# Splitting the first layer norm's normalisation across VectorE, GpSimd and ScalarE, with one readiness semaphore per engine

A Trainium2 kernel in raw Bass, reviewed for correctness before it was run.

## The reference

~~~python
import numpy as np
import jax
import jax.numpy as jnp
def _softmax(x, axis=-1):
    return jax.nn.softmax(x, axis=axis)
def _gelu(x):
    return jax.nn.gelu(x, approximate=True)
def _silu(x):
    return jax.nn.silu(x)
def _sigmoid(x):
    return jax.nn.sigmoid(x)
def _layernorm(x, axis=-1, eps=1e-05):
    m = jnp.mean(x, axis=axis, keepdims=True)
    v = jnp.var(x, axis=axis, keepdims=True)
    return (x - m) / jnp.sqrt(v + eps)
def _scatter_add(tgt, idx, src, axis=0):
    return tgt.at[idx].add(src)
def _segment_sum(src, seg, n):
    return jax.ops.segment_sum(src, seg, n)
kernel_name = 'mk_gnn_preln_d2_gnn_r8_fe1c5e'
def setup_inputs(seed: int=0):
    np.random.seed(seed)
    _w = jnp.asarray
    def _rec_inputs():
        import jax
        import jax.numpy as jnp
        _gk = jax.random.key(seed)
        x = -0.0003713 + 1 * jax.random.normal(jax.random.fold_in(_gk, 1), (6250, 128), jnp.float32)
        _s = jax.random.randint(jax.random.fold_in(_gk, 2), (100000,), 0, 6250, jnp.int32)
        _d = jax.random.randint(jax.random.fold_in(_gk, 3), (100000,), 0, 6250, jnp.int32)
        _loop = jnp.arange(6250, dtype=jnp.int32)
        src = jnp.concatenate([_s, _d, _loop])
        dst = jnp.concatenate([_d, _s, _loop])
        _o = jnp.argsort(dst, stable=True)
        src = src[_o]
        dst = dst[_o]
        edge_attr_128 = 9.41057e-06 + 1 * jax.random.normal(jax.random.fold_in(_gk, 13), (206250, 128), jnp.float32)
        return (x, src, dst, edge_attr_128)
    x, src, dst, edge_attr_128 = _rec_inputs()
    def _L0_gnn_setup():
        import jax, jax.numpy as jnp
        import numpy as np
        N_NODES = 12500
        N_EDGES = 200000
        D_IN = 128
        D_OUT = 128
        BN_EPS = 1e-05
        key = jax.random.key(seed)
        ks = jax.random.split(key, 6)
        X = jax.random.normal(ks[0], (N_NODES, D_IN), dtype=jnp.float32)
        W = jax.random.normal(ks[1], (D_OUT, D_IN), dtype=jnp.float32) * (1.0 / np.sqrt(D_IN))
        b = jax.random.normal(ks[2], (D_OUT,), dtype=jnp.float32) * 0.01
        gamma = jnp.ones((D_OUT,), dtype=jnp.float32)
        beta = jnp.zeros((D_OUT,), dtype=jnp.float32)
        src = jax.random.randint(ks[3], (N_EDGES,), 0, N_NODES, dtype=jnp.int64 if jax.config.read('jax_enable_x64') else jnp.int32)
        dst = jax.random.randint(ks[4], (N_EDGES,), 0, N_NODES, dtype=jnp.int64 if jax.config.read('jax_enable_x64') else jnp.int32)
        return {'X': X, 'W': W, 'b': b, 'gamma': gamma, 'beta': beta, 'src': src, 'dst': dst}
    _L0_gnn_all = _L0_gnn_setup()
    _L0_gnn_in = {k: v for k, v in _L0_gnn_all.items() if k in ('W', 'b', 'gamma', 'beta')}
    del _L0_gnn_all
    def _L1_gnn_setup():
        import jax, jax.numpy as jnp
        import numpy as np
        N_NODES = 12500
        N_EDGES = 200000
        N_GRAPHS = 64
        D_X = 128
        D_E = 128
        D_U = 128
        HIDDEN = 128
        OUT = 128
        IN_SIZE = D_X + D_E + D_U
        key = jax.random.key(seed)
        ks = jax.random.split(key, 10)
        x = jax.random.normal(ks[0], (N_NODES, D_X), dtype=jnp.float32)
        edge_index = jax.random.randint(ks[1], (2, N_EDGES), 0, N_NODES, dtype=jnp.int64)
        edge_attr = jax.random.normal(ks[2], (N_EDGES, D_E), dtype=jnp.float32)
        u = jax.random.normal(ks[3], (N_GRAPHS, D_U), dtype=jnp.float32)
        batch = jnp.sort(jax.random.randint(ks[4], (N_NODES,), 0, N_GRAPHS, dtype=jnp.int64))
        W1 = jax.random.normal(ks[5], (IN_SIZE, HIDDEN), dtype=jnp.float32) * (1.0 / np.sqrt(IN_SIZE))
        b1 = jnp.zeros((HIDDEN,), dtype=jnp.float32)
        W2 = jax.random.normal(ks[6], (HIDDEN, HIDDEN), dtype=jnp.float32) * (1.0 / np.sqrt(HIDDEN))
        b2 = jnp.zeros((HIDDEN,), dtype=jnp.float32)
        W3 = jax.random.normal(ks[7], (HIDDEN, OUT), dtype=jnp.float32) * (1.0 / np.sqrt(HIDDEN))
        b3 = jnp.zeros((OUT,), dtype=jnp.float32)
        return {'x': x, 'edge_index': edge_index, 'edge_attr': edge_attr, 'u': u, 'batch': batch, 'W1': W1, 'b1': b1, 'W2': W2, 'b2': b2, 'W3': W3, 'b3': b3}
    _L1_gnn_all = _L1_gnn_setup()
    _L1_gnn_in = {k: v for k, v in _L1_gnn_all.items() if k in ('u', 'W1', 'b1', 'W2', 'b2', 'W3', 'b3')}
    del _L1_gnn_all
    return {'x': x, 'src': src, 'dst': dst, 'edge_attr_128': edge_attr_128, 'L0_gnn_W': _L0_gnn_in['W'], 'L0_gnn_b': _L0_gnn_in['b'], 'L0_gnn_gamma': _L0_gnn_in['gamma'], 'L0_gnn_beta': _L0_gnn_in['beta'], 'L1_gnn_u': _L1_gnn_in['u'], 'L1_gnn_W1': _L1_gnn_in['W1'], 'L1_gnn_b1': _L1_gnn_in['b1'], 'L1_gnn_W2': _L1_gnn_in['W2'], 'L1_gnn_b2': _L1_gnn_in['b2'], 'L1_gnn_W3': _L1_gnn_in['W3'], 'L1_gnn_b3': _L1_gnn_in['b3']}
def reference(x, src, dst, edge_attr_128, L0_gnn_W, L0_gnn_b, L0_gnn_gamma, L0_gnn_beta, L1_gnn_u, L1_gnn_W1, L1_gnn_b1, L1_gnn_W2, L1_gnn_b2, L1_gnn_W3, L1_gnn_b3):
    import jax
    import jax.numpy as jnp
    def _L0_gnn_ref(X, W, b, gamma, beta, src, dst):
        import jax, jax.numpy as jnp
        import numpy as np
        N_NODES = 12500
        N_EDGES = 200000
        D_IN = 128
        D_OUT = 128
        BN_EPS = 1e-05
        H = X @ W.T + b
        mu = jnp.mean(H, axis=0)
        var = jnp.mean(jnp.square(H - mu), axis=0)
        H = (H - mu) * jax.lax.rsqrt(var + BN_EPS) * gamma + beta
        n = X.shape[0]
        ones = jnp.ones(dst.shape, dtype=H.dtype)
        deg_hat = 1.0 + jax.ops.segment_sum(ones, dst, num_segments=n)
        dinv = jax.lax.rsqrt(deg_hat)
        norm = dinv[src] * dinv[dst]
        msg = H[src] * norm[:, None]
        out = jax.ops.segment_sum(msg, dst, num_segments=n)
        out = out + H * (dinv * dinv)[:, None]
        return jax.nn.relu(out)
    def _L1_gnn_ref(x, edge_index, edge_attr, u, batch, W1, b1, W2, b2, W3, b3):
        import jax, jax.numpy as jnp
        import numpy as np
        N_NODES = 12500
        N_EDGES = 200000
        N_GRAPHS = 64
        D_X = 128
        D_E = 128
        D_U = 128
        HIDDEN = 128
        OUT = 128
        IN_SIZE = D_X + D_E + D_U
        edge_dst = edge_index[1]
        agg = jax.ops.segment_sum(edge_attr, edge_dst, num_segments=x.shape[0])
        model_in = jnp.concatenate([x, agg, u[batch]], axis=1)
        h = jax.nn.relu(model_in @ W1 + b1)
        h = jax.nn.relu(h @ W2 + b2)
        return h @ W3 + b3
    edge_index = jnp.stack([src, dst])
    batch0 = jnp.zeros((6250,), jnp.int32)
    h = jnp.maximum(_layernorm(x, axis=-1), 0.0)
    x = x + _L0_gnn_ref(h, L0_gnn_W, L0_gnn_b, L0_gnn_gamma, L0_gnn_beta, src, dst)
    h = jnp.maximum(_layernorm(x, axis=-1), 0.0)
    x = x + _L1_gnn_ref(h, edge_index, edge_attr_128, L1_gnn_u, batch0, L1_gnn_W1, L1_gnn_b1, L1_gnn_W2, L1_gnn_b2, L1_gnn_W3, L1_gnn_b3)
    return x
_drawn_inputs = setup_inputs
def setup_inputs(seed=0):
    import zlib
    import numpy as np
    out = dict(_drawn_inputs(seed))
    spreads = {'L0_gnn_gamma': (1.0, 0.6),
     'L0_gnn_beta': (0.0, 0.1),
     'L1_gnn_b1': (0.0, 0.345),
     'L1_gnn_b2': (0.0, 0.1),
     'L1_gnn_b3': (0.0, 0.1)}
    factors = {'L0_gnn_b': 8.0}
    for name, (base, spread) in spreads.items():
        noise = np.random.default_rng([zlib.crc32(name.encode()), seed]).standard_normal(out[name].shape)
        drawn = base * np.exp(spread * noise) if base else spread * noise
        out[name] = jnp.asarray(drawn.astype(out[name].dtype))
    for name, factor in factors.items():
        out[name] = (out[name] * factor).astype(out[name].dtype)
    return out
~~~

## The kernel before

This version passed the check below.

Parts that the change does not touch are left out, as marked.

~~~python
import math
from contextlib import ExitStack
import concourse.bass as bass
from concourse import mybir
F32 = mybir.dt.float32
BF16 = mybir.dt.bfloat16
F16 = mybir.dt.float16
I32 = mybir.dt.int32
I16 = mybir.dt.int16
ALU = mybir.AluOpType
ACT = mybir.ActivationFunctionType
AX = mybir.AxisListType
P = 128
GT = 5
GE = GT * P
CG = 4
CT = CG * GT
W = 32
WT = 6
CP = CT * WT
WC = 96
R = 3
WN = 3
TS = 80
SPARES = 16
EPS = 1e-5
NOWHERE = 20000.0
DB = 9
def gnn_kernel(nc, x, src, dst, edge_attr, w_gcn, b_gcn, gamma, beta, u, w1, b1, w2, b2, w3, b3, out):
    N, D = x.shape
    E = src.shape[0]
    NC = 512
    BC = NC // P
    NB = -(-N // P)
    CHUNKS = -(-NB // BC)
    FB = N // P
    TAILN = N - FB * P
    S = -(-E // (R * CT * P))
    STEPS = S
    GB = S * CG
    CC = R * S
    KC = R * S
    FULL = E // GE
    AW = N + WC
    KEYS = NB * WN
    MAIN = TS * (STEPS - 1)
    TILES = MAIN + SPARES
    MC = -(-MAIN // P)
    GC = -(-N // (WN * P))
    DEGS = GC * WN
    assert D == P and FULL == R * GB - 2 and E % GE and GB <= P and KEYS <= 256
    assert FB == NB - 1 == (CHUNKS - 1) * BC and AW >= NB * P and CC % DB == 2 * S % DB == 0 and N < NOWHERE / 2
    assert MC <= GC and MAIN * WN <= N and MC <= GC and DEGS >= NB
    OVER = (FULL + 1) * GE - E
    def width(c):
        return min(BC, NB - c * BC)
    src_padded = nc.dram_tensor("src_padded", (E + P,), I32, kind="Internal").ap()
    src_elements = src_padded.rearrange("(e a) -> e a", a=1)
    SRC_ROW = 1650
# ... lines 60 to 63 left out
    with ExitStack() as ctx:
        def sb(name, shape, dt=F32, scope=ctx):
            return scope.enter_context(nc.sbuf_tensor(name, shape, dt))
        def bank(name, shape, scope):
            return scope.enter_context(nc.psum_tensor(name, shape, F32))
        def sem(name, scope):
            return scope.enter_context(nc.semaphore(name))
        def chained(v, steps):
            count = [0]
            def link(ins):
                count[0] += 1
                ins.then_inc(steps, 1)
                v.wait_ge(steps, count[0])
            return link
        src_copied = sem("src_copied", ctx)
        dinv = sb("dinv", [P, NB])
# ... lines 80 to 98 left out
        UNSCALE = size[:, 1:2]
        def layer_norm_stats(v, link, stats, mean, var, rstd, shift, var_ready, root_ready, norm_ready, meanwhile=None):
            m0, m1, s0, s1 = stats[:, :, 1], stats[:, :, 4], stats[:, :, 2], stats[:, :, 5]
            v.tensor_tensor(mean[:], m0, m1, ALU.add)
            v.tensor_tensor(shift[:], m0, m1, ALU.subtract)
            link(v.tensor_tensor(rstd[:], s0, s1, ALU.add))
            v.tensor_scalar(mean[:], mean[:], 0.5, None, ALU.mult)
            link(v.scalar_tensor_tensor(out=shift[:], in0=shift[:], scalar=0.25, in1=shift[:],
                                        op0=ALU.mult, op1=ALU.mult))
            v.scalar_tensor_tensor(out=var[:], in0=rstd[:], scalar=1.0 / P, in1=shift[:],
                                   op0=ALU.mult, op1=ALU.add).then_inc(var_ready, 1)
            if meanwhile:
                meanwhile()
            v.wait_ge(root_ready, 1)
            link(v.reciprocal(rstd[:], rstd[:]))
            v.scalar_tensor_tensor(out=shift[:], in0=mean[:], scalar=-1.0, in1=rstd[:],
                                   op0=ALU.mult, op1=ALU.mult).then_inc(norm_ready, 1)
        iota_key = sb("iota_key", [P, KEYS, 2], F16)
# ... lines 117 to 143 left out
        FAR = 1000.0
        SPLIT = 11
        def flat(tile):
            return tile[:].rearrange("p g t -> p (g t)")
        def find_scale(v, link):
            v.scalar_tensor_tensor(out=size[:, 0:1], in0=GAMMA, scalar=-1.0, in1=GAMMA, op0=ALU.mult, op1=ALU.max)
# ... lines 150 to 216 left out
        h_t = acc[:, 0, 0:NB * P]
        xs = acc[:, 1, 0:NB * P].rearrange("p (b f) -> p b f", f=P)
        degree = ExitStack()
        HOTS = 4
# ... lines 221 to 233 left out
        BATCHES = CC // DB
# ... lines 235 to 247 left out
        def make_low(v, r):
            whole = [CP, P, S]
            return v.tensor_tensor(low_hot[r][:], node_low[:, r * S:(r + 1) * S].unsqueeze(1).to_broadcast(whole),
                                   iota_node[:], ALU.is_equal)
        def make_blocks(v, r):
            whole = [CP, NB, S]
            return v.tensor_tensor(block_hot[:, r], node_block[:, r * S:(r + 1) * S].unsqueeze(1).to_broadcast(whole),
                                   iota_node[:, 0:NB, :], ALU.is_equal)
        def weigh_blocks(v, r):
# ... lines 257 to 276 left out
        with ExitStack() as scope:
# ... lines 278 to 280 left out
            HELD_H = 4
            h_ring = sb("h_ring", [P, HELD_H, BC, P], scope=scope)
            minus_lim = sb("minus_lim", [GB, R], scope=scope)
            ht_ring = sb("ht_ring", [P, 2, NC], scope=scope)
            wg_t = sb("wg_t", [P, P], scope=scope)
            w_raw = sb("w_raw", [P, P], scope=scope)
            stats = sb("stats", [P, NB, 6], scope=scope)
            mean, var, rstd, shift = (sb(n, [P, NB], scope=scope) for n in ("mean", "var", "rstd", "shift"))
            bstats = sb("bstats", [P, CHUNKS, 6], scope=scope)
            tile_min = sb("tile_min", [GB, R, GT], scope=scope)
# ... lines 291 to 298 left out
            by_count = sb("by_count", [GB, R, WT, CG, GT], scope=scope)
            chunk_row = sb("chunk_row", [1, 2, KC], scope=scope)
            slot_row = sb("slot_row", [1, P], scope=scope)
            deg_row = sb("deg_row", [1, CP], scope=scope)
            ones_row = sb("ones_row", [1, P], scope=scope)
            start_all = sb("start_all", [P, R, S], scope=scope)
            turn = [bank(f"turn{k}", [P, 8, P], scope) for k in range(2)]
            ps_turn = [turn[k][:, 0:BC, :].rearrange("p b f -> p (b f)") for k in range(2)]
            ps_lin = [turn[k][:, BC:2 * BC, :].rearrange("p b f -> p (b f)") for k in range(2)]
            ps_rows_t = bank("ps_rows_t", [P, 8, P], scope)
            low_rows = ps_rows_t[0:1, 0:BC, :].rearrange("a b f -> a (b f)")[:, 0:R * GB]
            high_rows = ps_rows_t[0:1, BC:2 * BC, :].rearrange("a b f -> a (b f)")[:, 0:R * GB]
            ps_x = bank("ps_x", [P, 512], scope)
            ps_y = bank("ps_y", [P, 512], scope)
            DEG_AT = 2 * KC
            span_rows = turn[1][0:1, 7, 0:GB]
            (eps_ok, counting, dst_in, w_in, zeroed, ident_ok, consts, pen_ok, tiles_ok,
             groups_ok, turned, turn_read, lims, chosen, by_ok, rows_t, chunks_ok, slots_t, dve_step, pool_step, var_ok,
             root_ok, norm_ok, w_turned, wg_ready, h_ready, h_turned, ht_ready, lin_ready, lin_saved, bn_ok,
             minus_ok) = (sem(n, scope) for n in
                "eps_ok counting dst_in w_in zeroed ident_ok consts pen_ok tiles_ok "
                "groups_ok turned turn_read lims chosen by_ok rows_t chunks_ok slots_t dve_step pool_step var_ok "
                "root_ok norm_ok w_turned wg_ready h_ready h_turned ht_ready lin_ready lin_saved bn_ok "
                "minus_ok".split())
            W_LOADS = 7
            CONSTS = 7
            COUNT_AT = {1: (0, 1), 2: (2,), 3: (3,), 5: (4,), 6: (5,), 7: (6,), 8: (7,), 9: (8,)}
            assert BATCHES == 9
            ROW_LOADS = 4
            X_PARTS = 4
            XB = FB // X_PARTS
            assert FB % X_PARTS == 0
            x_in = [sem(f"x_in{k}", scope) for k in range(X_PARTS + 1)]
            with nc.Block() as block:
                @block.sync
                def _(sp):
                    both = 2 * GB * GE
                    sp.dma_start(raw_d[:, 0:2, :], dst[0:both].rearrange("(r g e) -> g r e", r=2, e=GE))\
                      .then_inc(dst_in, 16)
                    sp.dma_start(raw_d[0:GB - 2, 2, :], dst[both:FULL * GE].rearrange("(g e) -> g e", e=GE))\
                      .then_inc(dst_in, 16)
                    for g in (GB - 2, GB - 1):
                        sp.dma_start(raw_d[g:g + 1, 2, :], dst[E - GE:E].rearrange("(a e) -> a e", a=1))\
                          .then_inc(dst_in, 16)
                    sp.dma_start(xs[:, 0:XB, :], x_full[:, 0:XB, :]).then_inc(x_in[0], 16)
                    sp.dma_start(w_raw[:], w_gcn).then_inc(w_in, 16)
                    for k, vec in enumerate((b_gcn, gamma, beta, b1, b2)):
                        sp.dma_start(cols[:, k:k + 1], vec.rearrange("(p a) -> p a", a=1)).then_inc(w_in, 16)
                    sp.dma_start(U, u[0:1, :].rearrange("a p -> p a")).then_inc(w_in, 16)
                    sp.wait_ge(zeroed, 1)
                    sp.dma_start(xs[0:TAILN, FB, :], x[FB * P:N, :]).then_inc(x_in[X_PARTS], 16)
                    for k in range(1, X_PARTS):
                        sp.dma_start(xs[:, k * XB:(k + 1) * XB, :], x_full[:, k * XB:(k + 1) * XB, :])\
                          .then_inc(x_in[k], 16)
                    sp.dma_start(src_padded[0:E].rearrange("(a f) -> a f", f=SRC_ROW),
# ... lines 354 to 362 left out
                def _(pool):
                    link = chained(pool, pool_step)
                    pool.memset(xs[:, FB, :], 0.0).then_inc(zeroed, 1)
                    link(pool.memset(ident[:], 0.0))
                    pool.affine_select(out=ident[:], in_=ident[:], compare_op=ALU.not_equal, fill=1.0, base=0,
# ... lines 368 to 403 left out
                    for target, weight in ((ident_16, 1.0), (ident_part, WN / P), (ident_far, FAR)):
                        link(pool.tensor_scalar(target[:], ident[:], weight, None, ALU.mult))
                    link(pool.memset(upto[:], 1.0))
                    link(pool.affine_select(out=upto[:], in_=upto[:], compare_op=ALU.is_ge, fill=0.0, base=-1,
                                            pattern=[[WN, GC]], channel_multiplier=-1))
                    link(pool.memset(upto_one[:], 1.0))
                    link(pool.affine_select(out=upto_one[:], in_=upto_one[:], compare_op=ALU.is_ge, fill=0.0, base=-1,
                                            pattern=[[1, GC + 1]], channel_multiplier=-1))
                    link(pool.memset(own_tile[:], 1.0))
                    link(pool.affine_select(out=own_tile[:], in_=own_tile[:], compare_op=ALU.is_ge, fill=0.0, base=MAIN - 1,
                                            pattern=[[-P, GC]], channel_multiplier=-1))
                    link(pool.memset(value[:], 1.0))
                    link(pool.iota(value[:, :, WN + 1], [[WN * P, GC]], base=0, channel_multiplier=WN,
                                   allow_small_or_imprecise_dtypes=True))
                    link(pool.iota(spare_step[:], [[0, 1]], base=0, channel_multiplier=P,
                                   allow_small_or_imprecise_dtypes=True))
                    link(pool.memset(degs[:], 0.0))
                    link(pool.memset(over[:], 0.0))
                    pool.wait_ge(h_ready, CHUNKS)
                    pool.memset(acc[:, 1, :], 0.0)
                    pool.wait_ge(consts, CONSTS)
                @block.vector
                def _(v):
                    link = chained(v, dve_step)
                    v.memset(eps_col[:], EPS).then_inc(eps_ok, 1)
                    v.memset(dinv[:], 0.0)
                    v.wait_ge(ident_ok, 1)
                    v.tensor_reduce(in_chunk[:], ident[0:GB, 0:GB].rearrange("p (n g) -> p g n", g=CG), AX.X, ALU.add)
                    v.tensor_reduce(of_chunk[:], ident[0:GB, 0:GB].rearrange("p (n g) -> p n g", g=CG), AX.X,
                                    ALU.add).then_inc(chosen, 1)
                    v.wait_ge(counting, 1)
                    v.tensor_copy(iota_node[:], count_row[0:CP, 0:P].unsqueeze(2).to_broadcast([CP, P, S]))
                    link(v.tensor_copy(iota_key[:], count_row[:].unsqueeze(2).to_broadcast([P, KEYS, 2])))
                    v.wait_ge(dst_in, 16 * ROW_LOADS)
                    v.tensor_copy(edge_f[:, 0:2, :], raw_d[:, 0:2, :])
                    v.wait_ge(pen_ok, 1)
                    link(v.tensor_tensor(edge_f[:, 2, :], raw_d[:, 2, :], pen[:], ALU.add))
# ... lines 441 to 457 left out
                    v.wait_ge(x_in[X_PARTS], 16)
                    v.bn_stats(stats[:, FB, :], xs[:, FB, :])
                    for k in range(X_PARTS):
                        v.wait_ge(x_in[k], 16)
                        for b in range(k * XB, (k + 1) * XB):
                            ins = v.bn_stats(stats[:, b, :], xs[:, b, :])
                        if k == X_PARTS - 2:
                            v.wait_ge(w_turned, 1)
                            v.tensor_copy(wg_t[:], ps_y[:, 0:P]).then_inc(wg_ready, 1)
                    link(ins)
                    def first_hots():
                        v.wait_ge(turn_read, R)
                        v.wait_ge(consts, CONSTS)
                        make_hot(v, 0)
                        make_hot(v, 1)
                    layer_norm_stats(v, link, stats, mean, var, rstd, shift, var_ok, root_ok, norm_ok, first_hots)
                    v.wait_ge(rows_t, 1)
                    v.tensor_reduce(chunk_row[:, 0, :], low_rows.rearrange("a (c g) -> a c g", g=CG), AX.X, ALU.min)\
                     .then_inc(chunks_ok, 1)
                    v.tensor_reduce(chunk_row[:, 1, :], high_rows.rearrange("a (c g) -> a c g", g=CG), AX.X, ALU.max)
                    v.wait_ge(turn_read, 2 * R)
                    v.tensor_reduce(span_row[:, 0:1], span_rows, AX.X, ALU.max).then_inc(chunks_ok, 1)
                    def normalize(c):
                        if c >= HELD_H:
                            v.wait_ge(h_turned, c - HELD_H + 1)
                        for k in range(width(c)):
                            n = c * BC + k
                            ins = v.tensor_scalar(h_ring[:, c % HELD_H, k, :], xs[:, n, :], rstd[:, n:n + 1],
                                                  shift[:, n:n + 1], ALU.mult, ALU.add)
                        ins.then_inc(h_ready, 1)
                    v.wait_ge(norm_ok, 1)
                    normalize(0)
                    normalize(1)
                    v.wait_ge(slots_t, 1)
                    v.tensor_copy(deg_node[:], ps_x[0:CP, DEG_AT:DEG_AT + CC])
                    link(v.tensor_copy(start_all[:], ps_x[:, KC:2 * KC].rearrange("p (r s) -> p r s", r=R)))
                    v.tensor_tensor(slot_node[:], ps_x[:, 0:KC].rearrange("p (r s) -> p r s", r=R), start_all[:],
                                    ALU.subtract)
                    low_nodes(v, link)
                    make_hot(v, 2)
                    make_hot(v, 3)
                    normalize(2)
                    normalize(3)
                    v.tensor_copy(chunk_start[:], chunk_row[:, 0, :].rearrange("a (r s) -> a s r", r=R))
                    link(v.tensor_tensor(chunk_row[:, 1, :], chunk_row[:, 1, :], chunk_row[:, 0, :], ALU.subtract))
                    link(v.tensor_reduce(span_row[:, 1:2], chunk_row[:, 1, :], AX.X, ALU.max))
                    link(v.tensor_scalar(span_row[:, 0:2], span_row[:, 0:2], 0.0, None, ALU.max))
                    v.tensor_copy(span_int[:], span_row[:, 0:2])
                    def bn_part(c):
                        v.wait_ge(lin_saved, c + 1)
                        return v.bn_stats(bstats[:, c, :], h_t[:, c * NC:min(N, (c + 1) * NC)])
                    normalize(4)
                    make_hot(v, 4)
                    normalize(5)
                    make_hot(v, 5)
                    make_low(v, 0)
                    normalize(6)
                    make_hot(v, 6)
                    bn_part(0)
                    make_low(v, 1)
                    normalize(7)
                    make_hot(v, 7)
                    bn_part(1)
                    make_low(v, 2)
                    normalize(8)
                    make_hot(v, 8)
                    bn_part(2)
                    make_blocks(v, 0)
                    normalize(9)
                    bn_part(3)
                    make_blocks(v, 1)
                    normalize(10)
                    bn_part(4)
                    for c in range(11, CHUNKS):
                        normalize(c)
                        bn_part(c - 6)
                    v.wait_ge(w_in, 16 * W_LOADS)
# ... lines 535 to 539 left out
                    link(ins)
                    v.bn_aggr(bn[:, 0:2], bstats[:].rearrange("p c k -> p (c k)")).then_inc(bn_ok, 1)
                    begin_pass(v, link)
                    v.wait_ge(placed_deg, CC)
                    v.tensor_tensor(dinv[:], dinv[:], ps_x[:, 0:NB], ALU.add)
                @block.scalar
                def _(act):
                    def save_turn(k):
                        act.wait_ge(turned, k + 1)
                        if k < R:
                            act.copy(drel[:, k * GB:(k + 1) * GB].rearrange("p g t -> p t g"), turn[k % 2][:, 0:GT, 0:GB])\
                               .then_inc(turn_read, 1)
                        else:
                            act.copy(rel[:, k - R], turn[k % 2][:, 0:GT, 0:GB]).then_inc(turn_read, 1)
                    act.wait_ge(eps_ok, 1)
                    act.activation(bn[:, 7:8], eps_col[:], ACT.Sqrt)
                    act.wait_ge(minus_ok, 1)
                    for r in range(R):
                        act.activation(grow[:, r, :], edge_f[:, r, :], ACT.Identity, bias=minus_lim[:, r:r + 1])\
                           .then_inc(groups_ok, 1)
                    for k in range(2 * R):
                        save_turn(k)
                    act.wait_ge(var_ok, 1)
                    act.activation(rstd[:], var[:], ACT.Sqrt, bias=eps_col[:]).then_inc(root_ok, 1)
                    act.wait_ge(w_in, 16 * W_LOADS)
                    for c in range(CHUNKS + 1):
                        if c < CHUNKS:
                            n = width(c) * P
                            act.wait_ge(h_turned, c + 1)
                            if c >= 2:
                                act.wait_ge(lin_ready, c - 1)
                            act.activation(ht_ring[:, c % 2, 0:n], ps_turn[c % 2][:, 0:n], ACT.Relu).then_inc(ht_ready, 1)
                        if c >= 1:
                            k = c - 1
                            act.wait_ge(lin_ready, k + 1)
                            act.activation(h_t[:, k * NC:min(N, (k + 1) * NC)],
                                           ps_lin[k % 2][:, 0:min(N, (k + 1) * NC) - k * NC], ACT.Identity,
                                           bias=B_GCN).then_inc(lin_saved, 1)
                    act.wait_ge(bn_ok, 1)
                    act.activation(bn[:, 2:3], bn[:, 1:2], ACT.Sqrt, bias=eps_col[:])
                @block.tensor
                def _(pe):
                    def turn_rows(k):
                        if k >= 2:
                            pe.wait_ge(turn_read, k - 1)
# ... lines 585 to 591 left out
                    pe.wait_ge(w_in, 16 * W_LOADS)
                    pe.transpose(ps_y[:, 0:P], w_raw[:], ident[:]).then_inc(w_turned, 1)
                    pe.wait_ge(lims, 1)
                    for k in range(2 * R + 1):
# ... lines 596 to 607 left out
                        pe.wait_ge(groups_ok, k - R + 1)
                        turn_rows(k)
                    def find_slots():
                        pe.wait_ge(by_ok, 1)
                        pe.wait_ge(consts, CONSTS)
                        for r in range(R):
                            of_slot = by_slot[:, r].rearrange("g c n -> g (c n)")
                            pe.matmul(ps_x[:, r * S:(r + 1) * S], of_slot, of_chunk[:], start=True, stop=False)
                            pe.matmul(ps_x[:, r * S:(r + 1) * S], slot_row[:], ones_row[:, 0:S], start=False, stop=True)
                        for r in range(R):
                            mine = slice(DEG_AT + r * S, DEG_AT + (r + 1) * S)
                            of_slot = by_count[:, r].rearrange("g n c t -> g (n c t)")
                            pe.matmul(ps_x[0:CP, mine], of_slot, of_chunk[:], start=True, stop=False)
                            pe.matmul(ps_x[0:CP, mine], deg_row[:], ones_row[:, 0:S], start=False, stop=True)
                        pe.wait_ge(chunks_ok, 1)
                        pe.matmul(ps_x[:, KC:2 * KC], ones_row[:], chunk_row[:, 0, :], start=True, stop=True)\
                          .then_inc(slots_t, 1)
                    def turn_h(c):
                        pe.wait_ge(h_ready, c + 1)
                        if c >= 2:
                            pe.wait_ge(ht_ready, c - 1)
                        else:
                            pe.wait_ge(turn_read, 2 * R)
                        for k in range(width(c)):
                            ins = pe.transpose(ps_turn[c % 2][:, k * P:(k + 1) * P], h_ring[:, c % HELD_H, k, :], ident[:])
                        ins.then_inc(h_turned, 1)
                    def apply_linear(c):
                        n = width(c) * P
                        if c == 0:
                            pe.wait_ge(wg_ready, 1)
                        pe.wait_ge(ht_ready, c + 1)
                        if c == 1:
                            pe.wait_ge(chunks_ok, 2)
                        if c >= 2:
                            pe.wait_ge(lin_saved, c - 1)
                        pe.matmul(ps_lin[c % 2][:, 0:n], wg_t[:], ht_ring[:, c % 2, 0:n], start=True, stop=True)\
                          .then_inc(lin_ready, 1)
                    find_slots()
                    for c in range(CHUNKS + 1):
# ... lines 647 to 710 left out
        MLP_LOADS = 4
# ... lines 712 to 715 left out
        stats = after_plan[:, 0:6 * NB].rearrange("p (b k) -> p b k", k=6)
        mean, var, rstd, shift = (after_plan[:, (6 + k) * NB:(7 + k) * NB] for k in range(4))
        h2_ring = attr[:].rearrange("p g e -> p (g e)")[:, NB * P:NB * P + 2 * NC].rearrange("p (k n) -> p k n", n=NC)
        LEAD = 4
        GROUPS = [slice(0, LEAD * BC), slice(LEAD * BC, 8 * BC), slice(8 * BC, NB)]
        assert LEAD * NC <= CG * GE and NB * P >= 2 * CG * GE
        ROWS = 3
        KB = 4
        def chunk(rows_of, c):
            return rows_of[:, c * BC:c * BC + width(c), :].rearrange("p b f -> p (b f)")
        def take_block_stats(v, c):
            for b in range(c * BC, c * BC + width(c)):
                ins = v.bn_stats(stats[:, b, :], x_again[:, b, :])
            return ins
        def find_variance(v, link, blocks, var_ready):
            m0, m1, s0, s1 = (stats[:, blocks, k] for k in (1, 4, 2, 5))
            v.tensor_tensor(mean[:, blocks], m0, m1, ALU.add)
            v.tensor_tensor(shift[:, blocks], m0, m1, ALU.subtract)
            link(v.tensor_tensor(rstd[:, blocks], s0, s1, ALU.add))
            v.tensor_scalar(mean[:, blocks], mean[:, blocks], 0.5, None, ALU.mult)
            link(v.scalar_tensor_tensor(out=shift[:, blocks], in0=shift[:, blocks], scalar=0.25,
                                        in1=shift[:, blocks], op0=ALU.mult, op1=ALU.mult))
            v.scalar_tensor_tensor(out=var[:, blocks], in0=rstd[:, blocks], scalar=1.0 / P,
                                   in1=shift[:, blocks], op0=ALU.mult, op1=ALU.add).then_inc(var_ready, 1)
        def find_shift(v, link, blocks, norm_ready):
            link(v.reciprocal(rstd[:, blocks], rstd[:, blocks]))
            v.scalar_tensor_tensor(out=shift[:, blocks], in0=mean[:, blocks], scalar=-1.0,
                                   in1=rstd[:, blocks], op0=ALU.mult, op1=ALU.mult).then_inc(norm_ready, 1)
        def take_root(act, blocks, root_ready):
            act.activation(rstd[:, blocks], var[:, blocks], ACT.Sqrt, bias=eps_col[:]).then_inc(root_ready, 1)
        def normalize_chunk(act, c):
            for k in range(width(c)):
                n = c * BC + k
                ins = act.activation(h2_ring[:, c % 2, k * P:(k + 1) * P], x_again[:, n, :], ACT.Relu,
                                     scale=rstd[:, n:n + 1], bias=shift[:, n:n + 1])
            return ins
        def load_attr(sp, a, groups):
            c, r = divmod(a, R)
# ... lines 754 to 757 left out
        KEY_BATCHES = -(-MC // KB)
        with ExitStack() as scope:
# ... lines 760 to 771 left out
            low_16, high_16 = (sb(n, [P, 2, KB, P], F16, scope) for n in ("low_16", "high_16"))
            ps_rows = [bank(f"ps_rows{k}", [P, BC, P], scope) for k in range(ROWS)]
            ps_self = [bank(f"ps_self{k}", [P, NC], scope) for k in range(2)]
            ps_plan = bank("ps_plan", [P, 512], scope)
# ... lines 776 to 794 left out
            def held(b):
                return min(KB, MC - b * KB)
            with nc.Block() as block:
                @block.gpsimd
                def _(pool):
                    def scale(c):
                        n = width(c) * P
                        pool.tensor_scalar(scaled[:, c, 0:n], h_t[:, c * NC:c * NC + n], bn[:, 4:5], bn[:, 6:7],
                                           ALU.mult, ALU.add).then_inc(scaled_ok, 1)
# ... lines 804 to 811 left out
                    for c in range(CHUNKS):
                        scale(c)
                        if c >= 5:
                            gather_sources(c - 5)
# ... lines 816 to 820 left out
                def _(pe):
                    def turn_rows(c):
                        pe.wait_ge(scaled_ok, c + 1)
                        if c >= ROWS:
                            pe.wait_ge(low_ready, c - ROWS + 1)
                        for k in range(width(c)):
                            ins = pe.transpose(ps_rows[c % ROWS][:, k, :], scaled[:, c, k * P:(k + 1) * P], ident[:])
                        ins.then_inc(h_back, 1)
                    def turn_self(c):
                        pe.wait_ge(low_ready, c + 1)
                        if c >= 2:
                            pe.wait_ge(self_saved, c - 1)
                        for k in range(width(c)):
                            n = c * BC + k
                            part = ps_self[c % 2][:, k * P:(k + 1) * P]
                            pe.matmul(part, table_sb[:, n, 0, :], ident_16[:], start=True, stop=False)
# ... lines 837 to 889 left out
                def _(act):
                    act.wait_ge(kept, 1)
                    act.activation(dinv[:], dinv[:], ACT.Sqrt, bias=1.0).then_inc(deg_root, 1)
                    act.wait_ge(dinv_ok, 1)
                    def save_high(c):
                        act.wait_ge(h_back, c + 1)
                        for k in range(width(c)):
                            n = c * BC + k
                            ins = act.activation(table_sb[:, n, 0, :], ps_rows[c % ROWS][:, k, :], ACT.Copy,
                                                 scale=dinv[:, n:n + 1])
                        ins.then_inc(high_ready, 1)
                    def save_self(c):
                        n = width(c) * P
                        act.wait_ge(self_turned, c + 1)
                        act.activation(h_t[:, c * NC:c * NC + n], ps_self[c % 2][:, 0:n], ACT.Copy, scale=UNSCALE)\
                           .then_inc(self_saved, 1)
                    def save_low(b):
# ... lines 907 to 933 left out
                def _(v):
# ... lines 935 to 968 left out
                    def mark(n):
                        whole = [P, MC, P // 2, 2]
                        return v.tensor_tensor(passed[:, n].rearrange("p k (r b) -> p k r b", b=2),
                                               iota_edge.rearrange("p (r b) -> p r b", b=2).unsqueeze(1).to_broadcast(whole),
                                               sizes_16[:, n].unsqueeze(2).to_broadcast(whole), ALU.is_ge)
# ... lines 974 to 1036 left out
        OCT = 8
        QUAD = 4
        OCTS = TS // OCT
        QUADS = TS // QUAD
        LAG = 4
        SLOTS = TS * WN
        PART = [range(2 * NB * j // TS, 2 * NB * (j + 1) // TS) for j in range(TS)]
        SUM_AT, SHORT_SUM_AT, LATE_SUM_AT = 24, 10, 56
        PLACE_AT, SHORT_PLACE_AT, LATE_PLACE_AT = 40, 15, 72
        PARTS = 2 * NB
        SHORT = 17
        HELD = 4
        LATE = SHORT + 1
        SHORT_PART = [range(PARTS * j // (SPARES - LAG), PARTS * (j + 1) // (SPARES - LAG)) for j in range(SPARES - LAG)]
        QUICK = 40
        QUICK_PART = [range(PARTS * j // QUICK, PARTS * (j + 1) // QUICK) for j in range(QUICK)]
        SPARE_ADDS = 4
        PLACES = R * S
# ... lines 1055 to 1464 left out
        with ExitStack() as scope:
# ... lines 1466 to 1480 left out
            TURNED_IN = {0: range(4, 6), 1: range(6, 8), 2: range(8, 10), 3: range(10, 12), 4: range(12, CHUNKS)}
            MEASURED_IN = {2: 1, 5: 2}
            NORMAL_IN = {3: 1, 6: 2}
            M1_AT, M2_AT, M3_AT, Y_AT = 1, 2, 3, 4
            SLOTS_ALL = range(CHUNKS + Y_AT)
            with nc.Block() as block:
                @block.sync
                def _(sp):
                    sp.wait_ge(zeroed, 1)
                    sp.dma_start(xs[0:TAILN, FB, :], x[FB * P:N, :]).then_inc(tail_in, 16)
                    for c in range(CHUNKS):
                        sp.wait_ge(y_ready, c + 1)
                        rows_of = y_ring[:, c % 2, :].rearrange("p (b f) -> p b f", b=BC)
                        if c < CHUNKS - 1:
                            sp.dma_start(out_full[:, c * BC:(c + 1) * BC, :], rows_of).then_inc(y_out[c % 2], 16)
                        else:
                            sp.dma_start(out[FB * P:N, :], rows_of[0:TAILN, 0, :]).then_inc(y_out[c % 2], 16)
# ... lines 1498 to 1500 left out
                def _(pool):
                    pool.memset(xs[:, FB, :], 0.0).then_inc(zeroed, 1)
                    for s in SLOTS_ALL:
                        for c in TURNED_IN.get(s, ()):
# ... lines 1505 to 1522 left out
                def _(v):
# ... lines 1524 to 1529 left out
                    for s in SLOTS_ALL:
# ... lines 1531 to 1538 left out
                        if s in NORMAL_IN:
                            v.wait_ge(root_ok, NORMAL_IN[s])
                            find_shift(v, link, GROUPS[NORMAL_IN[s]], norm_ok)
                        if 0 <= s < CHUNKS:
                            v.wait_ge(h2_turned, s + 1)
                            if s >= 2:
                                v.wait_ge(m1_ready, s - 1)
                            v.tensor_copy(slot(h2t_ring, s), ps_h2[s % 2][:, 0:width(s) * P]).then_inc(h2t_ready, 1)
                        if s >= 1:
                            for c in TURNED_IN.get(s - 1, ()):
# ... lines 1549 to 1553 left out
                def _(act):
                    def take_relu(c):
# ... lines 1556 to 1563 left out
                        ins.then_inc(relu_ready, 1)
                    def normalize(c):
                        if c >= LEAD:
                            act.wait_ge(norm_ok, (c >= LEAD) + (c >= 8))
                        act.wait_ge(h2_turned, c - 1)
                        normalize_chunk(act, c).then_inc(h2_ready, 1)
# ... lines 1570 to 1644 left out
_INS = ['x', 'src', 'dst', 'edge_attr_128', 'L0_gnn_W', 'L0_gnn_b', 'L0_gnn_gamma', 'L0_gnn_beta', 'L1_gnn_u',
        'L1_gnn_W1', 'L1_gnn_b1', 'L1_gnn_W2', 'L1_gnn_b2', 'L1_gnn_W3', 'L1_gnn_b3']
_OUTS = [((6250, 128), 'float32')]
def kernel(**inputs):
# ... lines 1649 to 1654 left out
    for name in _INS:
        a = _np.ascontiguousarray(inputs[name])
        arrays[f"in_{name}_dram"] = a
        args.append(nc.dram_tensor(f"in_{name}_dram", a.shape, _mybir.dt.from_np(a.dtype), kind="ExternalInput").ap())
    for i, (shape, dtype) in enumerate(_OUTS):
        dt = _mybir.dt.from_np(_np.dtype(dtype))
        args.append(nc.dram_tensor(f"out_{i}_dram", shape, dt, kind="ExternalOutput").ap())
# ... lines 1662 to 1666 left out
~~~

## The change

The thirteen chunks of the first layer norm were all normalised on VectorE, which also builds the one-hot matrices in that stage. The change gives chunks 2, 6 and 10 to GpSimd and 3, 5, 7 and 9 to ScalarE, and leaves 0, 1, 4, 8, 11 and 12 on VectorE. The single counter `h_ready` becomes `h_by_dve`, `h_by_pool` and `h_by_act`, so TensorE waits on the engine that made the chunk it is about to transpose. The four-slot `h_ring` and its release through `h_turned` are kept.

~~~diff
--- before.py
+++ after.py
@@ -313,16 +313,25 @@
             DEG_AT = 2 * KC
             span_rows = turn[1][0:1, 7, 0:GB]
             (eps_ok, counting, dst_in, w_in, zeroed, ident_ok, consts, pen_ok, tiles_ok,
              groups_ok, turned, turn_read, lims, chosen, by_ok, rows_t, chunks_ok, slots_t, dve_step, pool_step, var_ok,
-             root_ok, norm_ok, w_turned, wg_ready, h_ready, h_turned, ht_ready, lin_ready, lin_saved, bn_ok,
+             root_ok, norm_ok, w_turned, wg_ready, h_by_dve, h_by_pool, h_by_act, h_turned, ht_ready, lin_ready, lin_saved, bn_ok,
              minus_ok) = (sem(n, scope) for n in
                 "eps_ok counting dst_in w_in zeroed ident_ok consts pen_ok tiles_ok "
                 "groups_ok turned turn_read lims chosen by_ok rows_t chunks_ok slots_t dve_step pool_step var_ok "
-                "root_ok norm_ok w_turned wg_ready h_ready h_turned ht_ready lin_ready lin_saved bn_ok "
+                "root_ok norm_ok w_turned wg_ready h_by_dve h_by_pool h_by_act h_turned ht_ready lin_ready lin_saved bn_ok "
                 "minus_ok".split())
             W_LOADS = 7
             CONSTS = 7
+            BY_POOL, BY_ACT = (2, 6, 10), (3, 5, 7, 9)
+            BY_DVE = tuple(c for c in range(CHUNKS) if c not in BY_POOL + BY_ACT)
+            def h_is_ready(pe, c):
+                for made, ready in ((BY_DVE, h_by_dve), (BY_POOL, h_by_pool), (BY_ACT, h_by_act)):
+                    if c in made:
+                        pe.wait_ge(ready, made.index(c) + 1)
+            def h_slot_is_free(engine, c):
+                if c >= HELD_H:
+                    engine.wait_ge(h_turned, c - HELD_H + 1)
             COUNT_AT = {1: (0, 1), 2: (2,), 3: (3,), 5: (4,), 6: (5,), 7: (6,), 8: (7,), 9: (8,)}
             assert BATCHES == 9
             ROW_LOADS = 4
             X_PARTS = 4
@@ -418,9 +427,18 @@
                     link(pool.iota(spare_step[:], [[0, 1]], base=0, channel_multiplier=P,
                                    allow_small_or_imprecise_dtypes=True))
                     link(pool.memset(degs[:], 0.0))
                     link(pool.memset(over[:], 0.0))
-                    pool.wait_ge(h_ready, CHUNKS)
+                    pool.wait_ge(norm_ok, 1)
+                    for c in BY_POOL:
+                        h_slot_is_free(pool, c)
+                        for k in range(width(c)):
+                            n = c * BC + k
+                            ins = pool.tensor_scalar(h_ring[:, c % HELD_H, k, :], xs[:, n, :], rstd[:, n:n + 1],
+                                                     shift[:, n:n + 1], ALU.mult, ALU.add)
+                        ins.then_inc(h_by_pool, 1)
+                    pool.wait_ge(h_by_dve, len(BY_DVE))
+                    pool.wait_ge(h_by_act, len(BY_ACT))
                     pool.memset(acc[:, 1, :], 0.0)
                     pool.wait_ge(consts, CONSTS)
                 @block.vector
                 def _(v):
@@ -477,15 +495,16 @@
                     v.tensor_reduce(chunk_row[:, 1, :], high_rows.rearrange("a (c g) -> a c g", g=CG), AX.X, ALU.max)
                     v.wait_ge(turn_read, 2 * R)
                     v.tensor_reduce(span_row[:, 0:1], span_rows, AX.X, ALU.max).then_inc(chunks_ok, 1)
                     def normalize(c):
-                        if c >= HELD_H:
-                            v.wait_ge(h_turned, c - HELD_H + 1)
+                        if c not in BY_DVE:
+                            return
+                        h_slot_is_free(v, c)
                         for k in range(width(c)):
                             n = c * BC + k
                             ins = v.tensor_scalar(h_ring[:, c % HELD_H, k, :], xs[:, n, :], rstd[:, n:n + 1],
                                                   shift[:, n:n + 1], ALU.mult, ALU.add)
-                        ins.then_inc(h_ready, 1)
+                        ins.then_inc(h_by_dve, 1)
                     v.wait_ge(norm_ok, 1)
                     normalize(0)
                     normalize(1)
                     v.wait_ge(slots_t, 1)
@@ -561,9 +580,20 @@
                         save_turn(k)
                     act.wait_ge(var_ok, 1)
                     act.activation(rstd[:], var[:], ACT.Sqrt, bias=eps_col[:]).then_inc(root_ok, 1)
                     act.wait_ge(w_in, 16 * W_LOADS)
+                    act.wait_ge(norm_ok, 1)
+                    def normalize(c):
+                        h_slot_is_free(act, c)
+                        for k in range(width(c)):
+                            n = c * BC + k
+                            ins = act.activation(h_ring[:, c % HELD_H, k, :], xs[:, n, :], ACT.Identity,
+                                                 scale=rstd[:, n:n + 1], bias=shift[:, n:n + 1])
+                        ins.then_inc(h_by_act, 1)
+                    normalize(BY_ACT[0])
                     for c in range(CHUNKS + 1):
+                        if c + 2 in BY_ACT[1:]:
+                            normalize(c + 2)
                         if c < CHUNKS:
                             n = width(c) * P
                             act.wait_ge(h_turned, c + 1)
                             if c >= 2:
@@ -622,9 +652,9 @@
                         pe.wait_ge(chunks_ok, 1)
                         pe.matmul(ps_x[:, KC:2 * KC], ones_row[:], chunk_row[:, 0, :], start=True, stop=True)\
                           .then_inc(slots_t, 1)
                     def turn_h(c):
-                        pe.wait_ge(h_ready, c + 1)
+                        h_is_ready(pe, c)
                         if c >= 2:
                             pe.wait_ge(ht_ready, c - 1)
                         else:
                             pe.wait_ge(turn_read, 2 * R)
~~~

## The check

The check is the build for the chip, then a run in the instruction-level simulator with its race detector on. The run must end, and the outputs must be finite and agree with the reference within bounds. The ways it can end:

A. it passes
B. a data race: two accesses to the same memory (SBUF, PSUM or DRAM) that nothing orders, a PSUM bank conflict among them
C. a semaphore race: a wait that different increments can meet, or an increment or clear that is not ordered with a wait and can change what the wait sees
D. deadlock or hang: instructions wait on each other for ever, whether the build finds the cycle, the simulator stops, or the run times out
E. NaN or inf turns up in an output or on the way
F. wrong values: finite, but they differ from the reference by more than the check allows
G. a read of memory that was never written or still holds another tile's data, or an access out of bounds
H. the build refuses the kernel: no space, an operand or instruction that the hardware rules do not allow, or a check of the builder such as low-precision accumulation
I. the chip stops the program with an error

## The review, before the run

The sizes are N = 6250, NB = 49, CHUNKS = 13 and HELD_H = 4. `BY_DVE` works out to (0, 1, 4, 8, 11, 12). The three tuples cover 0 to 12 once each.

**Readiness counts.** Each new semaphore has one incrementing engine.
- VectorE still calls `normalize` in ascending order and returns early for foreign chunks, so it makes 6 increments.
- GpSimd loops over `BY_POOL` and makes 3.
- ScalarE makes chunk 3 before its loop. `if c + 2 in BY_ACT[1:]` then gives 5, 7 and 9 at c = 3, 5 and 7, so it makes 4.

`made.index(c) + 1` therefore names exactly the increment for chunk c. No wait can be met by another engine's progress. The name tuple and the split string list the semaphores in the same order.

**`h_ring` reuse.** Slot c % 4 is rewritten only after `engine.wait_ge(h_turned, c - HELD_H + 1)`, when TensorE has transposed chunk c - 4. TensorE had itself waited for that chunk's writer. This orders changes of writer too: slot 1 goes from VectorE (1) to ScalarE (5, 9), and slot 3 from ScalarE (3, 7) to VectorE (11). Slot 2 is always GpSimd's.

**Inputs of the new writers.** Both wait `norm_ok` ≥ 1, raised by the VectorE instruction that writes `shift`, after a linked reciprocal of `rstd`. VectorE had already waited on every `x_in`, so the loads of `xs` are ordered transitively. ScalarE's own Sqrt into `rstd` is ordered through `root_ok`, the reciprocal and `norm_ok`.

**Deadlock.**
- ScalarE's slot waits are for `h_turned` ≥ 2, 4 and 6 at c = 3, 5 and 7. Earlier trips had already waited for 3, 5 and 7, so these never block.
- GpSimd needs only `norm_ok`, then `h_turned` ≥ 3 and 7. Its earlier visible work sits ahead of that wait. VectorE needs `consts` before `norm_ok`, but the visible GpSimd operations after `norm_ok` raise no `consts`.
- VectorE's `normalize(8)` needs five transposes, of chunks 0 to 4, all produced without it.
- `bn_part(2)` needs ScalarE's trip 3, whose chunk 5 needs only `h_turned` ≥ 2.
- `normalize(11)` needs chunk 7, made in ScalarE's trip 5. `normalize(12)` needs chunk 8, made earlier by VectorE.

No cycle appears.

**Clearing `xs`.** `pool.memset(acc[:, 1, :], 0.0)` overwrites `xs`. It waits `h_by_dve` ≥ 6 and `h_by_act` ≥ 4, covering the other two readers.

GpSimd's own reads after its last `h_turned` wait, chunk 10 last, are ordered only by program order. The Trainium skill's GPSIMD Engine Reference says each core keeps its own 16 partitions and starts an instruction after finishing its share of the previous one. Its stale-read warning concerns partitions written by a different core. Here each partition is read and then overwritten by the same core, so the write cannot pass the read. A detector demanding a semaphore for same-engine write-after-read would object, so this line deserves the least trust.

**PSUM.** TensorE may now reach chunks 2 and 3 earlier.
- `turn_h` still waits `ht_ready` c - 1 before reusing `ps_turn[c % 2]`.
- `apply_linear` still waits `lin_saved` c - 1, and `chunks_ok` ≥ 2 before chunk 1 overwrites the bank holding `span_rows`.
- Chunks 0 and 1 remain on VectorE, so the early order against its reads of `ps_y` and `span_rows` is unchanged.

**Lost implicit order.** `h_ready` ≥ c + 1 used to imply that VectorE had built the hot batches `COUNT_AT` schedules at c. If the omitted counting code leaned on that instead of its own semaphore, it would now race. Reuse of the four hot buffers could not have relied on `h_turned`: `make_hot(v, 4)` follows a wait for only one transpose, while batch 0 is counted at c = 1. An explicit handshake is therefore very likely.

**Operands and numerics.** GpSimd `tensor_scalar` with two [P, 1] fp32 scalars is already used in `scale`. ScalarE with pointer scale and bias is already used in `normalize_chunk`. Identity of scale·x + bias is the same affine, and Relu still follows in `ht_ring`. All operands are SBUF fp32. There are no new buffers, and two more semaphores net.

Chances: A 0.83, B 0.09, C 0.015, D 0.025, E 0.005, F 0.01, G 0.005, H 0.015, I 0.005.

Forecast: A.

## The result

The version failed with a data race.

~~~text
RaceCondition: Single-core race (core 0)
WRITE(acc) without proper synchronization with prior op READ(acc) which is Pool instruction #53, but this WRITE is only synchronized with Pool instructions through #52.
Prior Instruction I-163 :  PL TensorScalarPtr wait:S[h_turned]>=7 out=[dt.float32@h_ring_set+1024:[[2048, 128], [1, 128]]] in=[dt.float32@acc_set+11466:[[12692, 128], [1, 128]], dt.float32@rstd_set+40:[[49, 128], [1, 1]], dt.float32@shift_set+40:[[49, 128], [1, 1]]] op0=AluOpType.mult reverse0=False op1=AluOpType.add reverse1=False apply_transpose=False is_tensor_scalar_addr=False is_scalar_tensor_tensor=False is_tensor_tensor_scan=False negate_second_output=False 
Current Instruction I-169 :  PL Memset wait:S[h_by_act]>=4 out=[dt.float32@acc_set+6346:[[12692, 128], [1, 6346]]] mode=Const constant=0 
~~~

## The repair

A later version passed the same check. Against the failing version:

~~~diff
--- before.py
+++ after.py
@@ -430,18 +430,19 @@
                     link(pool.memset(over[:], 0.0))
                     pool.wait_ge(norm_ok, 1)
                     for c in BY_POOL:
                         h_slot_is_free(pool, c)
                         for k in range(width(c)):
                             n = c * BC + k
                             ins = pool.tensor_scalar(h_ring[:, c % HELD_H, k, :], xs[:, n, :], rstd[:, n:n + 1],
                                                      shift[:, n:n + 1], ALU.mult, ALU.add)
                         ins.then_inc(h_by_pool, 1)
+                    pool.wait_ge(h_by_pool, len(BY_POOL))
                     pool.wait_ge(h_by_dve, len(BY_DVE))
                     pool.wait_ge(h_by_act, len(BY_ACT))
                     pool.memset(acc[:, 1, :], 0.0)
                     pool.wait_ge(consts, CONSTS)
                 @block.vector
                 def _(v):
                     link = chained(v, dve_step)
                     v.memset(eps_col[:], EPS).then_inc(eps_ok, 1)
                     v.memset(dinv[:], 0.0)
~~~

## Why

**What the lines do.** The change makes GpSimd a reader of `xs` through `pool.tensor_scalar(h_ring[:, c % HELD_H, k, :], xs[:, n, :], ...)`. `xs` is a view of `acc[:, 1, 0:NB * P]`. Further down the same queue stands `pool.memset(acc[:, 1, :], 0.0)`, which overwrites it. In the failing version only two waits stand between the loop and the memset: `pool.wait_ge(h_by_dve, len(BY_DVE))` and `pool.wait_ge(h_by_act, len(BY_ACT))`. They cover the readers on VectorE and ScalarE. Nothing covers GpSimd's own last reads.

**Reading the message.** The row half of `acc` starts at AW = 6250 + 96 = 6346. The earlier instruction reads at `acc_set+11466`, and 11466 - 6346 = 5120 = 40 · 128. That is block n = 40, which the scalars at `rstd_set+40` and `shift_set+40` confirm. Block 40 is k = 0 of chunk 10, the last entry of `BY_POOL`. Its attached wait, `h_turned` ≥ 7, is 10 - 4 + 1 from `h_slot_is_free`. The memset writes 6346 elements from 6346, so it covers that block.

**Why the order stops at #52.** Chunk 6 is provably finished. Its last `tensor_scalar` raises `h_by_pool` to 2, TensorE waits for that in `h_is_ready`, and its transposes then raise `h_turned` to 7. GpSimd waits for that value before chunk 10. If the tool's number counts only engine instructions, #52 is chunk 6's last one (block 27) and #53 is chunk 10's first.

No later wait reaches chunk 10:
- The sixth `h_by_dve` increment is chunk 12, and the highest `h_turned` value its queue has waited for is 9.
- The fourth `h_by_act` increment is chunk 9, whose own slot wait is `h_turned` ≥ 6 and whose queue has by then waited for `h_turned` ≥ 7 in trip 6.
- Chunk 10's own completion would show in `h_by_pool` = 3, then in `h_turned` = 11 and the counts that follow from it, and the memset waits for none of them.

The detector does not count program order on GpSimd as a guarantee that an earlier read has finished. It therefore reports the write after read. Blocks 41 to 43 are in the same position, although the message names only block 40.

Before the change every normalising read was on VectorE, so `pool.wait_ge(h_ready, CHUNKS)` covered them all. When the one counter was split into three, two of the three were carried to the memset.

**The repair.** The single added line `pool.wait_ge(h_by_pool, len(BY_POOL))` removes the fault. `len(BY_POOL)` is 3, and the third increment sits on block 43, the last `tensor_scalar` of chunk 10. GpSimd is the semaphore's only incrementer, so the value 3 cannot be met early. The run passed with the increment on the last of the four instructions, so for this detector it also covers the three before it. The line adds no cycle, because GpSimd waits only for its own earlier work.

The wait is a real ordering by completion, so it does more than quiet the report. The repair changes nothing else, so the rest of the split, including the ring handover and the per-engine counts, stands as written.

**What is not settled.** The runs do not show a wrong value from this overlap. They also do not show whether waiting on `h_turned` ≥ 11 instead would pass (not run).

## On a chip

No run shows harm on a chip. The Trainium skill's GPSIMD Engine Reference warns of stale reads only where a different core wrote the partitions, while here each core would read and then clear its own 16 partitions in turn, which suggests no damage. It does not state a guarantee for this write after read, so the added wait is the ordering that the evidence here supports.

## The review in hindsight

The review found the exact place and then forecast A. It wrote that GpSimd's reads after its last `h_turned` wait, "chunk 10 last, are ordered only by program order", and that a "detector demanding a semaphore for same-engine write-after-read would object". It gave B only 0.09.

The step that went wrong is letting "so the write cannot pass the read" settle the forecast. It was drawn from the page's account of when a core starts its next instruction; no run here contradicts it, but the page does not offer it as a guarantee for a write after a read. It answered a question about the chip, while the check was a run with the race detector on.

The code leaned the other way. `chained` gives GpSimd a semaphore wait after each linked instruction, and successive steps such as `link(pool.memset(upto[:], 1.0))` and the `affine_select` on the same tile use it. Program order on that queue is not relied on there. The review had seen that the memset waits for the other two readers and not for GpSimd's own; what it did not do was treat the missing `h_by_pool` wait as the fault.

The remaining checks, on counts, ring slots and deadlock, agree with the later version, which passed with those lines unchanged.

## What to carry to other kernels

When one readiness counter is split per engine, take every wait on the old counter and check that the new waits still cover all the work it stood for, including work now done by the engine that does the waiting. When work moves onto the engine that later overwrites its input, an ordering that used to be cross-engine becomes same-engine, and here, on GpSimd, the race detector still asked for a completion semaphore. Follow the waits back to the last instruction they prove finished, and compare that with the last reader.
